# A change to a kernel

A Trainium2 kernel in raw Bass. Each change is traced through the code before it is run; then its result is given, and at the end why.

## The inputs

From the reference program:

~~~python
kernel_name = 'mk_metaformer_d2_conv_nhwc384_r4_db607d'
~~~

The reference program's inputs, by name, type and shape:

~~~text
x: float32 [16, 16, 16, 96]
L0_conv_qkv_w: float32 [288, 96]
L0_conv_qkv_b: float32 [288]
L0_conv_proj_w: float32 [96, 96]
L0_conv_proj_b: float32 [96]
L0_conv_logit_scale: float32 [12, 1, 1]
L0_conv_cpb_w1: float32 [128, 2]
L0_conv_cpb_b1: float32 [128]
L0_conv_cpb_w2: float32 [12, 128]
L0_ffn_W1: float32 [384, 96]
L0_ffn_b1: float32 [384]
L0_ffn_W2: float32 [96, 384]
L0_ffn_b2: float32 [96]
L1_conv_w_q: float32 [96, 96]
L1_conv_b_q: float32 [96]
L1_conv_w_off0: float32 [3, 3, 16, 96]
L1_conv_b_off0: float32 [96]
L1_conv_ln_g: float32 [96]
L1_conv_ln_b: float32 [96]
L1_conv_w_offp: float32 [16, 2]
L1_conv_w_k: float32 [96, 96]
L1_conv_b_k: float32 [96]
L1_conv_w_v: float32 [96, 96]
L1_conv_b_v: float32 [96]
L1_conv_w_o: float32 [96, 96]
L1_conv_b_o: float32 [96]
L1_ffn_gate_w: float32 [96, 4]
L1_ffn_gate_b: float32 [4]
L1_ffn_w1: float32 [4, 96, 384]
L1_ffn_b1: float32 [4, 384]
L1_ffn_w2: float32 [4, 384, 96]
L1_ffn_b2: float32 [4, 96]
~~~

## The kernel

This version passes the check below. Parts that the changes do not touch are left out, as marked.

~~~python
from contextlib import ExitStack
import concourse.bass as bass
from concourse import mybir
F32 = mybir.dt.float32
BF16 = mybir.dt.bfloat16
I32 = mybir.dt.int32
ALU = mybir.AluOpType
ACT = mybir.ActivationFunctionType
AX = mybir.AxisListType
RMAX = bass.bass_isa.ReduceOp.max
P = 128
IMAGES = 16
SIDE = 16
TOK = SIDE * SIDE
TILES = TOK // P
C = 96
HEADS = 12
HD = C // HEADS
PAIRS = HEADS // 2
SLOT = 64
SPLIT = 6 * HD
MASKROWS = 5
MAXCOL = SPLIT + MASKROWS
FULL = MAXCOL + 3
WIN = 64
# ... lines 26 to 33 left out
DG = 6
GC = C // DG
# ... lines 36 to 48 stand in the diff
        def sb(name, shape, dt=F32):
            return ctx.enter_context(nc.sbuf_tensor(name, shape, dt))
        ident = sb("ident", [P, P])
# ... lines 52 to 76 left out
        wkv = sb("wkv", [P, 2 * C])
        wo = sb("wo", [P, C])
        wg = sb("wg", [P, EXPERTS])
# ... lines 80 to 113 left out
        xraw = sb("xraw", [P, TILES, C])
        xin = sb("xin", [P, TILES, C])
        xres = sb("xres", [P, TILES, C])
# ... lines 117 to 119 left out
        b_xn = sb("b_xn", [P, TILES, C])
        f_xnt = sb("f_xnt", [P, TOK])
        b_xnt = sb("b_xnt", [P, TOK])
        xst = sb("xst", [P, TOK])
# ... lines 124 to 133 left out
        va = sb("va", [P, TILES, HEADS, 32])
        nm = sb("nm", [P, TILES, 2, PAIRS])
        nmr = sb("nmr", [P, TILES, 2, PAIRS])
        prob = sb("prob", [P, 4, 2, TOK])
        ot = sb("ot", [P, 3, TOK])
        rec = sb("rec", [P, TILES, HEADS])
        on = sb("on", [P, TILES, C])
        ont = sb("ont", [P, TOK])
        hb = sb("hb", [P, 3, MT, TOK])
        ycl = sb("ycl", [C, TOK])
        qpad = sb("qpad", [P, 3, SIDE + 2, SIDE])
        tn = sb("tn", [P, TILES, C])
        tnt = sb("tnt", [P, TOK])
        th = sb("th", [C, 2, TOK])
        hat = sb("hat", [C, 2, TOK])
        xz = sb("xz", [P, TILES, DG // 2, 2, 2 * GC])
# ... lines 150 to 155 stand in the diff
        eq = sb("eq", [P, TILES, EXPERTS, EXPERTS])
        acc = sb("acc", [P, TILES, C])
        ps = ctx.enter_context(nc.psum_tensor("ps", [P, 8, 512], F32))
        def bank_bf(b):
# ... lines 160 to 170 stand in the diff
            def __init__(self, name, n):
                self.sem = ctx.enter_context(nc.semaphore(name))
# ... lines 173 to 176 left out
        def signals(prefix, owner, **counts):
            for k, n in counts.items():
                made[prefix + k] = (Signal(prefix + k, n), owner)
        def plain_sem(name):
# ... lines 181 to 186 stand in the diff
        setup_pe = plain_sem("setup_pe")
        setup_act = plain_sem("setup_act")
        gam = [plain_sem(f"gamma{n}") for n in range(2)]
        gam_all = [plain_sem(f"gamma_all{n}") for n in range(2)]
        gam_ready = [plain_sem(f"gamma_ready{n}") for n in range(2)]
        own_sems = {k: plain_sem(k) for k in ("dve_first", "dve_mid", "dve_last", "dve_sample", "pool_split")}
        signals("a_", "sp", x_in=48, x1_out=48)
        signals("a_", "dve", var=1, xn=1, qk=2, nm=2, prob=2, on=2, x1=1, var2=1, xn2=1, gm=1)
        signals("a_", "pool", rstd=1, va=1, split=1, rstd2=1)
        signals("a_", "act", xnt=1, sq=2, qkv_sb=2, v=1, copies=1, qt_sb=2, kt_sb=2, q2t_sb=2, exp=2, ot=1, ont=1,
                x2t_sb=1, y1_sb=1)
        signals("a_", "pe", xt=1, qkv=2, qt=2, kt=2, s=2, q2t=2, st=2, pv=1, otr=2, ontp=1, proj=1,
                x2t=1, y1=1)
# ... lines 200 to 212 stand in the diff
        def waits(eng, prefix, i):
            def w(name, k):
                sig = made[prefix + name][0]
                eng.wait_ge(sig.sem, sig.at(i, k))
            return w
# ... lines 218 to 221 left out
        settled = {k: plain_sem("settled_" + k) for k in ("sp", "pool", "pe")}
        def settle(eng, who):
            eng.sem_inc(settled[who], 1)
# ... lines 225 to 230 left out
        def run_pass(eng, order, behind, **parts):
            last = max(behind.values())
            def turn(j, there):
                turn_of(order, {c: p(j - behind[c]) for c, p in parts.items() if there(behind[c])})
            for j in range(1, last + 1):
                turn(j, lambda n: n < j)
            with eng.Fori(last + 1, IMAGES + 1) as j:
                turn(j, lambda n: True)
            for j in range(IMAGES + 1, IMAGES + last + 1):
                turn(j, lambda n: j - n <= IMAGES)
        def kept(i, k=0):
            return slots(i)[:, TILES * C * k:TILES * C * (k + 1)].rearrange("p (t c) -> p t c", c=C)
        def queries_keys(i):
            return slots(i)[:, TILES * C:3 * TILES * C].rearrange("p (n c) -> p n c", c=HD)
        def slots(i):
            return y1all[:, bass.ds(i - 1, 1)].rearrange("p a m n -> p (a m n)")
        class Own:
            def __init__(self, eng, sem):
                self.eng, self.sem, self.n = eng, own_sems[sem], 0
                eng.sem_clear(self.sem)
            def mark(self, ins):
                ins.then_inc(self.sem, 1)
                self.n += 1
                return self.n
            def wait(self, n):
                self.eng.wait_ge(self.sem, n)
            def link(self, ins):
                self.wait(self.mark(ins))
# ... lines 259 to 264 left out
        def _(sp):
            prime(sp, "sp")
            for t, name in loads:
                sp.dma_start(t[:], A[name]).then_inc(weights_in, 16)
            sp.wait_ge(setup_act, 2)
            sp.dma_start(bt_dram, bt_sb[:, :]).then_inc(bt_dma, 16)
            sp.wait_ge(bt_dma, 16)
            for rj in range(8):
                src = bass.AP(bt_dram.tensor, bt_dram.offset + rj * 15, [[1, 8], [REL, HEADS], [1, 7 * 15 + 8]])
                sp.dma_start(ebraw[rj * 8:rj * 8 + 8, :, 0:7 * 15 + 8], src).then_inc(bt_dma, 16)
            sp.wait_ge(setup_dve, DSETUP)
            sp.wait_ge(setup_pool, PZERO)
            for k in range(3):
                for t in range(TILES):
                    sp.dma_start(bias3[k:k + 1, :, t, :], bpart[:, k, 0:EXPERTS * C].rearrange("p (h n) -> p h n", h=2)).then_inc(bias_dma, 16)
                sp.dma_start(cbias3[k:k + 1, :], bpart[:, k, EXPERTS * C:]).then_inc(bias_dma, 16)
            cut = TOK - SHIFT * SIDE - P
            def shifted(i):
                base = (i - 1) * TOK
# ... lines 284 to 286 left out
            def project_a(i):
                w = waits(sp, "a_", i)
                w("xn", 0)
                settle(sp, "sp")
                for rows_, t, part in shifted(i):
                    sp.dma_start(xin[part, t, :], A["x"][rows_, :]).then_inc(S("a_x_in"), 16)
# ... lines 293 to 300 left out
            def finish_a(i):
                w = waits(sp, "a_", i)
# ... lines 303 to 305 left out
                settle(sp, "sp")
                for rows_, t, part in shifted(i):
                    sp.dma_start(x1_dram[rows_, :], xres[part, t, :]).then_inc(S("a_x1_out"), 16)
                for _ in range(ORDER_A.count("f") - 2):
# ... lines 310 to 325 stand in the diff
                for axis in range(2):
                    sp.dma_start(hat_dram[axis].rearrange("r g q -> g r q"), hat[:, axis, :]).then_inc(S("c_hat_out"), 16)
                w("xst", 0)
# ... lines 329 to 346 stand in the diff
                    yield
            def experts_c(i):
                w = waits(sp, "c_", i)
                base = (i - 1) * TOK
                for _ in range(ORDER_C.count("e") - 1):
                    yield
                w("acc", 2)
# ... lines 354 to 360 stand in the diff
            g = nc.gpsimd
            prime(pool, "pool")
# ... lines 363 to 385 left out
            def power(half, ready):
                n = norms[half]
                g.tensor_tensor(n["rstd"][:], n["veps"][:], neghalf[:, 0:TILES], ALU.pow).then_inc(S(ready), 1)
            def values_in(w, values, ready):
                w("pv", 0)
                w("v", 1)
                settle(pool, "pool")
                g.tensor_copy(va[:, :, :, 0:HD], values).then_inc(ready, 1)
            def split(own, src, ready):
                st = stack[:].rearrange("p a t h c -> p (a t h) c")
# ... lines 396 to 406 left out
                g.tensor_copy(st[:, half[1], HD * 3:HD * 4], rs[:, half[1]]).then_inc(ready, 1)
# ... lines 408 to 423 left out
            def attend_a(i):
                values_in(waits(pool, "a_", i), v_new[:], S("a_va"))
# ... lines 426 to 435 left out
            run_pass(pool, ORDER_A, BEHIND_A, p=project_a, r=split_a, a=attend_a, f=finish_a)
            pool.wait_ge(gam[0], 1)
            g.partition_all_reduce(ggall[:, 0], gg[:, 0], P, RMAX).then_inc(gam_all[0], 1)
            pool.wait_ge(gam[1], 1)
# ... lines 440 to 447 stand in the diff
                w("var", 1)
                power("p", "c_rstd")
# ... lines 450 to 458 left out
                w("xst", 0)
                w("xn", 1)
                settle(pool, "pool")
                for odd in range(2):
                    ins = g.tensor_copy(xz[:, :, :, odd, GC * odd:GC * odd + GC],
# ... lines 464 to 500 stand in the diff
            v = nc.vector
            prime(dve, "dve")
# ... lines 503 to 525 left out
            for g in range(GROUPS):
                v.tensor_scalar(w1s[0:C, g1 * g:g1 * (g + 1)], w1[:, g1 * g:g1 * (g + 1)], wmean[0:C, 0, g:g + 1], None, ALU.subtract).then_inc(setup_dve, 1)
                v.tensor_scalar(w2s[:, :, gw * g:gw * (g + 1)], w2[:, :, gw * g:gw * (g + 1)], wmean[:, 1, g:g + 1], None, ALU.subtract).then_inc(setup_dve, 1)
# ... lines 529 to 538 left out
            def norm(half, own, srcs, eps, ready):
                n = norms[half]
                for t in range(TILES):
                    own.mark(v.bn_stats(n["stats"][:, t, :], srcs[t]))
                own.wait(own.n)
                for t in range(TILES):
                    own.mark(v.bn_aggr(n["mv"][:, t, :], n["stats"][:, t, :]))
                own.wait(own.n)
                v.tensor_scalar(n["veps"][:], n["mv"][:, :, 1], eps, None, ALU.add).then_inc(S(ready), 1)
            def normed(half, dst, srcs):
                n = norms[half]
                for t in range(TILES):
                    ins = v.tensor_scalar(dst[:, t, :], srcs[t], n["mv"][:, t, 0:1], n["rstd"][:, t:t + 1], ALU.subtract, ALU.mult)
                return ins
            def both(v_):
                return [v_[:, t, :] for t in range(TILES)]
            def negmax_parts(own, ts):
                part = lambda k: stack[:, 0, ts, :, MAXCOL + k].rearrange("p t (b a) -> p t a b", a=2)
# ... lines 557 to 642 left out
            def gammas(n, gm, qs):
# ... lines 644 to 650 left out
                v.tensor_copy(qs[:, 0:QIMG].rearrange("p (g n) -> p g n", n=GIMG),
                              gs[:, n].to_broadcast([P, GROUPS, GIMG])).then_inc(gam_ready[n], 1)
                dve.wait_ge(gam_ready[n], 1)
            dve.wait_ge(S("a_gm"), IMAGES + 1)
# ... lines 655 to 657 left out
            for n in range(QIMG + BLAG):
# ... lines 659 to 664 left out
                if n >= BLAG:
                    w("y2_sb", n - BLAG + 1)
                    v.tensor_reduce(gm2[0:C, n - BLAG:n - BLAG + 1], y2all[:, n - BLAG, :],
                                    AX.X, ALU.max, apply_absolute_value=True).then_inc(S("b_gm"), 1)
            dve.wait_ge(S("b_gm"), 2 * QIMG)
            gammas(1, gm2, qs2)
            def offsets_c(i):
                w = waits(dve, "c_", i)
# ... lines 673 to 675 left out
                v.tensor_scalar(ycl[:], ycl[:], -LIM, None, ALU.max).then_inc(S("c_ycl"), 1)
# ... lines 677 to 679 left out
                v.tensor_tensor(xin[:], xraw[:], tiles(0, C), ALU.add).then_inc(S("c_xadd"), 1)
# ... lines 681 to 686 left out
                normed("p", f_xn, both(xin)).then_inc(S("c_xn"), 1)
# ... lines 688 to 696 left out
                row = lambda x: x[:, :].rearrange("p (a c) -> p a c", a=1).to_broadcast([P, TILES, C])
                own.link(v.tensor_tensor(tn[:], tn[:], row(lng), ALU.mult))
                v.tensor_tensor(tn[:], tn[:], row(lnb), ALU.add).then_inc(S("c_cn"), 1)
# ... lines 700 to 702 left out
                w("hat_out", 0)
                w("tanh", 1)
                flat = lambda x: x[:].rearrange("p a n -> p (a n)")
                own.link(v.scalar_tensor_tensor(flat(th), flat(th), SIDE / 2.0, flat(posc), ALU.mult, ALU.add))
                own.link(v.scalar_tensor_tensor(flat(hat), flat(th), -1.0, flat(th), ALU.mult, ALU.min))
# ... lines 708 to 770 stand in the diff
                    mine = sc[:, t, :].to_broadcast([P, EXPERTS, EXPERTS])
                    own.mark(v.tensor_tensor(gt[:, t], other, mine, ALU.is_gt))
# ... lines 773 to 779 left out
                own.link(v.tensor_reduce(eq[:, :, :, 0], gt[:], AX.X, ALU.add))
                own.link(v.tensor_scalar(eq[:, :, :, 0], eq[:, :, :, 0], 1.5, None, ALU.is_lt))
                own.link(v.tensor_tensor(sc[:], sc[:], eq[:, :, :, 0], ALU.mult))
                yield
                own.link(v.tensor_reduce(scs[:], sc[:], AX.X, ALU.add))
# ... lines 785 to 791 stand in the diff
                        w("out", 0)
                    w("y", half + 1)
                    for e in range(2):
                        src = acc if half or e else xres
                        for t in range(TILES):
                            ins = v.scalar_tensor_tensor(acc[:, t, :], tiles(7, 2 * C)[:, t, C * e:C * e + C],
                                                         sc[:, t, 2 * half + e:2 * half + e + 1], src[:, t, :], ALU.mult, ALU.add)
                            if e == 0:
                                own.mark(ins)
                        if e == 0:
                            own.wait(own.n)
# ... lines 803 to 812 stand in the diff
            prime(act, "act")
# ... lines 814 to 838 left out
            def turned(w, sig, k, x, t, bank):
                w(sig, k)
                return a.copy(stackt[:, x, :, P * t:P * t + P], bank_bf(bank))
            def project_a(i):
# ... lines 843 to 845 left out
                a.copy(f_xnt[0:C, :], ps[0:C, 0, 0:TOK]).then_inc(S("a_xnt"), 1)
# ... lines 847 to 849 left out
                for t in range(TILES):
                    w("qkv", t + 1)
                    a.activation(sq[:, t].rearrange("p a h c -> p (a h c)"), ps[:, t, 0:2 * C], ACT.Square).then_inc(S("a_sq"), 1)
                    a.copy(qkv_sb[:, t, :], ps[:, t, 0:3 * C]).then_inc(S("a_qkv_sb"), 1)
                yield
                yield
            def split_a(i):
# ... lines 857 to 859 left out
                a.copy(v_new[:].rearrange("p t h c -> p t (h c)"), qkv_sb[:, :, 2 * C:3 * C]).then_inc(S("a_v"), 1)
# ... lines 861 to 865 left out
            def attend_a(i):
                w = waits(act, "a_", i)
                for t in range(TILES):
                    turned(w, "qt", t + 1, 0, t, 2 + 2 * t).then_inc(S("a_qt_sb"), 1)
                    turned(w, "kt", t + 1, 1, t, 3 + 2 * t).then_inc(S("a_kt_sb"), 1)
                yield
                yield
                for t in range(TILES):
                    turned(w, "q2t", t + 1, 0, t, 2 + 2 * t).then_inc(S("a_q2t_sb"), 1)
# ... lines 875 to 887 left out
            def finish_a(i):
# ... lines 889 to 891 left out
                a.copy(ont[0:C, :], ps[0:C, 6, 0:TOK]).then_inc(S("a_ont"), 1)
# ... lines 893 to 895 left out
                a.copy(b_xnt[0:C, :], ps[0:C, 6, 0:TOK]).then_inc(S("a_x2t_sb"), 1)
# ... lines 897 to 917 left out
            def offsets_c(i):
                w = waits(act, "c_", i)
# ... lines 920 to 922 left out
                a.copy(f_xnt[0:C, :], ps[0:C, 0, 0:TOK]).then_inc(S("c_xnt"), 1)
# ... lines 924 to 926 left out
                qc = ps[0:C, 0, 0:TOK].rearrange("p (r c) -> p r c", c=SIDE)
                a.copy(qpad[0:C, 0, 1:1 + SIDE, 1:SIDE], qc[:, :, 0:SIDE - 1])
                a.copy(qpad[0:C, 1, 1:1 + SIDE, :], qc)
                a.copy(qpad[0:C, 2, 1:1 + SIDE, 0:SIDE - 1], qc[:, :, 1:SIDE]).then_inc(S("c_qpad"), 1)
                a.copy(kept(i, 1), ps[:, 0, TOK:TOK + TILES * C].rearrange("p (t c) -> p t c", c=C)).then_inc(S("c_q_new"), 1)
# ... lines 932 to 939 left out
                a.copy(tnt[0:C, :], ps[0:C, 0, 0:TOK]).then_inc(S("c_tnt"), 1)
                yield
                w("offs", 1)
                a.activation(th[:].rearrange("p a n -> p (a n)"), ps[0:C, 0, :], ACT.Tanh).then_inc(S("c_tanh"), 1)
# ... lines 944 to 982 stand in the diff
                    a.activation(prob[:, u % 4].rearrange("p b n -> p (b n)"), ps[:, 4 + u % 2, :], ACT.Exp,
# ... lines 984 to 1006 stand in the diff
                        w("h1", 2 * e + k + 1)
                        a.activation(hb[:, e % 2].rearrange("p m n -> p (m n)")[:, 2 * TOK * k:2 * TOK * k + n_], ps[:, 6, 0:n_],
                                     ACT.Gelu).then_inc(S("c_h"), 1)
                        yield
# ... lines 1011 to 1017 stand in the diff
            prime(pe, "pe")
            def mm(o, l, r, start=True, stop=True):
                return m.matmul(o, l, r, start=start, stop=stop)
            def turn(bank, x, t):
                for b in range(PAIRS):
                    ins = m.transpose(bank_bf(bank)[:, b, :], stack[:, x, t].rearrange("p h c -> p (h c)")[:, P * b:P * b + P], identb[:])
                return ins
            def cols(t):
                return slice(P * t, P * t + P)
# ... lines 1027 to 1029 left out
            mm(ps[0:C, 0, 0:GROUPS], onesm[0:C, 0:C], wsum[0:C, :]).then_inc(setup_pe, 1)
            pe.wait_ge(setup_dve, 8)
            mm(ps[:, 0, 0:GROUPS], onesm[:, :], wsum[:, :]).then_inc(setup_pe, 1)
            mm(ps[:, 1, 0:REL], cpb_w1[:], table[:]).then_inc(setup_pe, 1)
            pe.wait_ge(setup_act, 1)
            mm(ps[0:HEADS, 2, 0:REL], cpb_w2[:], hid_t[:]).then_inc(setup_pe, 1)
# ... lines 1036 to 1045 left out
            def project_a(i):
# ... lines 1047 to 1055 left out
                for t in range(TILES):
                    mm(ps[:, t, 0:3 * C], f_xnt[:, cols(t)], wqkv[:]).then_inc(S("a_qkv"), 1)
# ... lines 1058 to 1062 left out
            def attend_a(i):
# ... lines 1064 to 1067 left out
                for t in range(TILES):
                    turn(2 + 2 * t, 0, t).then_inc(S("a_qt"), 1)
                    turn(3 + 2 * t, 1, t).then_inc(S("a_kt"), 1)
# ... lines 1071 to 1099 left out
                for t in range(TILES):
                    w("prob", t + 1)
                    settle(pe, "pe")
                    for h in range(HEADS):
                        for k in range(2):
                            at = (h % 2) * PAIRS * WIN + (h // 2) * WIN
                            to = (3 * t + h // 4) * WIN
# ... lines 1107 to 1149 left out
            def offsets_c(i):
                w = waits(pe, "c_", i)
# ... lines 1152 to 1164 left out
                mm(ps[0:C, 0, 0:TOK], wq[:], f_xnt[:]).then_inc(S("c_qc"), 1)
# ... lines 1166 to 1188 left out
                w("tnt", 1)
                for k in range(2):
                    ins = mm(ps[0:C, 0, TOK * k:TOK * k + TOK], woffp[:, k, :], tnt[:])
                ins.then_inc(S("c_offs"), 1)
# ... lines 1193 to 1281 stand in the diff
                for t in range(TILES):
                    for s in range(3):
# ... lines 1284 to 1321 stand in the diff
                        for k in range(MT):
                            ins = mm(tiles(7, 2 * C)[:, t, C * (e % 2):C * (e % 2) + C], hb[:, e % 2, k, cols(t)], we2[:, e, k, :],
# ... lines 1324 to 1330 left out
                for e in range(1, EXPERTS):
# ... lines 1332 to 1334 left out
                    yield
                    up(e, 1)
# ... lines 1337 to 1343 stand in the diff
    c["ident"] = np.eye(P, dtype=np.float32)
    perm = np.zeros((P, P), np.float32)
# ... lines 1346 to 1377 left out
def _layout(a):
    import numpy as np
    row = lambda v: np.asarray(v).reshape(1, -1)
# ... lines 1381 to 1398 left out
    w0 = np.asarray(a["L1_conv_w_off0"]).reshape(9, GC, C)
    wc = np.zeros((C, 9, C), w0.dtype)
    wp = np.asarray(a["L1_conv_w_offp"])
    wf = np.zeros((C, 2, C), wp.dtype)
# ... lines 1403 to 1410 stand in the diff
    L["wkv"] = full(np.concatenate([a["L1_conv_w_k"], a["L1_conv_w_v"]], 1),
                   np.concatenate([row(a["L1_conv_b_k"]), row(a["L1_conv_b_v"])], 1))
    L["wo"] = full(a["L1_conv_w_o"], row(a["L1_conv_b_o"]))
    L["wg"] = full(a["L1_ffn_gate_w"], row(a["L1_ffn_gate_b"]))
# ... lines 1415 to 1435 left out
~~~

## The check

Each version is built for the chip and then run in the instruction-level simulator with its race detector on. The run must end, and the outputs must be finite and agree with the reference within bounds. A version can fail by a data race, a semaphore race, a deadlock, NaN or inf, wrong values, a read of memory that it has not written, or a refusal by the build. The simulator fills memory that was never written with NaN and refuses most reads of bytes that still belong to an earlier tile.

## Change 1, to the kernel above

~~~diff
--- before.py
+++ after.py
@@ -36,13 +36,13 @@
 EXPERTS = 4
 REL = 15 * 15
 SHIFT = 4
-ORDER_A = "afafpfaafprfrarpp"
-ORDER_C = "eeeoeeosaeaasaseeeoaaeeeaooseoeaokokkeaeassaaooaaoaoao"
+ORDER_A = "apfaffapfrarpfapr"
+ORDER_C = "eeeeeeeeeeeeaaaaaaaaaaaakkkbbbbbbbbbsssssssssoooooooooooo"
 HBUFS = 3
 YBANKS = 4
 BLAG = 2
 BEHIND_A = dict(p=0, r=1, a=2, f=3)
-BEHIND_C = dict(o=0, s=1, k=2, a=3, e=4)
+BEHIND_C = dict(o=0, s=1, k=2, b=2, a=3, e=4)
 def build_program(nc, A, out):
     ctx = ExitStack()
     with ctx:
@@ -150,6 +150,7 @@
         haty = sb("haty", [P, TILES, DG, TOK])
         hatx = sb("hatx", [P, DG, TOK])
         sc = sb("sc", [P, TILES, EXPERTS])
+        gl = sb("gl", [P, TILES, EXPERTS])
         scm = sb("scm", [P, TILES])
         scs = sb("scs", [P, TILES])
         gt = sb("gt", [P, TILES, EXPERTS, EXPERTS])
@@ -160,11 +161,9 @@
             return ps[:, b, 0:384].bitcast(BF16).rearrange("p (a c) -> p a c", c=P)
         def tile_probs(t):
             return prob[:, 2 * t:2 * t + 2].rearrange("p a b c -> p (a b c)")[:, 0:HEADS * WIN]
-        def score_bank(n):
-            return 2 if n % 2 else 4
         def tiles(b, n):
             return ps[:, b, 0:TILES * n].rearrange("p (t c) -> p t c", c=n)
-        x1_dram = nc.dram_tensor("x1_scratch", [IMAGES * TOK, C], F32).ap()
+        x1_dram = nc.dram_tensor("x1_scratch", [(IMAGES + 1) * TOK, C], F32).ap()
         hat_dram = nc.dram_tensor("hat_scratch", [2, SIDE, DG, TOK], F32).ap()
         bt_dram = nc.dram_tensor("bt_scratch", [HEADS, REL], F32).ap()
         class Signal:
@@ -181,6 +180,7 @@
             return ctx.enter_context(nc.semaphore(name))
         weights_in = plain_sem("weights_in")
         bt_dma = plain_sem("bt_dma")
+        spare_out = plain_sem("spare_out")
         bias_dma = plain_sem("bias_dma")
         setup_dve = plain_sem("setup_dve")
         setup_pool = plain_sem("setup_pool")
@@ -200,13 +200,13 @@
         signals("b_", "dve", cl=QIMG, gm=QIMG)
         signals("b_", "act", h=QIMG, y2_sb=QIMG)
         signals("b_", "pe", y2=QIMG)
-        signals("c_", "sp", x_in=16, hat_out=32, hat_in=48, out=16)
-        signals("c_", "dve", ycl=1, xadd=1, var=1, xn=1, cvar=1, cn=1, hat=1, mul=4, nm=12, parts=1,
+        signals("c_", "sp", x_in=16, hat_out=32, hat_in0=48, hat_in1=48, out=16)
+        signals("c_", "dve", ycl=1, xadd=1, var=1, xn=1, cvar=1, cn=1, hat=1, mul=DG, nm=12, parts=1,
                 on=2, x3=1, var3=1, xn3=1, gsub=1, acc=2)
-        signals("c_", "pool", rstd=1, crstd=1, xz=1, pmul=2, va=1, split=1, rstd3=1)
-        signals("c_", "act", xnt=1, qpad=1, q_new=1, cg=1, tnt=1, tanh=1, xst_sb=1, k_sb=1, v=1,
+        signals("c_", "pool", rstd=1, crstd=1, xz=1, va=1, split=1, rstd3=1)
+        signals("c_", "act", xnt=1, qpad=1, q_new=1, cg=1, tnt=1, tanh=1, xst_sb=1, kv_sb=2,
                 copies=1, qt_sb=2, kt_sb=2, q2t_sb=2, exp=12, ot=3, ont=1, x3t_sb=1, gexp=1, h=8)
-        signals("c_", "pe", yt=1, xt=1, qc=1, q=1, conv=1, tt=1, offs=1, xst=1, kv=1,
+        signals("c_", "pe", yt=1, xt=1, qc=1, q=1, conv=1, tt=1, offs=1, xst=1, kv=2,
                 qt=2, kt=2, s=12, q2t=2, st=12, pv=12, otr=2, ontp=1, proj=1, x3t=1, gate=1, h1=8, y=2)
         def S(name):
             return made[name][0].sem
@@ -310,16 +310,17 @@
                     yield
             run_pass(sp, ORDER_A, BEHIND_A, p=project_a, r=split_a, a=attend_a, f=finish_a)
             sp.wait_ge(S("a_x1_out"), (IMAGES + 1) * 48)
+            sp.dma_start(x1_dram[IMAGES * TOK:, :].rearrange("(t p) c -> p t c", p=P), xres[:, :, :]).then_inc(spare_out, 16)
+            sp.wait_ge(spare_out, 16)
             sp.wait_ge(gam_ready[1], 1)
+            sp.dma_start(xraw[:, :, :], x1_dram[0:TOK, :].rearrange("(t p) c -> p t c", p=P)).then_inc(S("c_x_in"), 16)
             def offsets_c(i):
                 w = waits(sp, "c_", i)
-                base = (i - 1) * TOK
-                w("xadd", 0)
+                yield
+                w("xadd", 1)
                 settle(sp, "sp")
-                sp.dma_start(xraw[:, :, :], x1_dram[bass.ds(base, TOK), :].rearrange("(t p) c -> p t c", p=P)).then_inc(S("c_x_in"), 16)
-                yield
-                yield
-                for _ in range(ORDER_C.count("o") - 3):
+                sp.dma_start(xraw[:, :, :], x1_dram[bass.ds(i * TOK, TOK), :].rearrange("(t p) c -> p t c", p=P)).then_inc(S("c_x_in"), 16)
+                for _ in range(ORDER_C.count("o") - 2):
                     yield
                 w("hat", 1)
                 settle(sp, "sp")
@@ -329,18 +330,23 @@
                 settle(sp, "sp")
                 w("hat_out", 32)
                 settle(sp, "sp")
-                row = DG * TOK
-                src = bass.AP(hat_dram.tensor, hat_dram.offset + SIDE * row, [[0, SIDE // 2], [row, SIDE], [1, row]])
-                sp.dma_start(hatx[:].rearrange("p g q -> p (g q)"), src).then_inc(S("c_hat_in"), 16)
-                for t in range(TILES):
-                    src = bass.AP(hat_dram.tensor, hat_dram.offset + t * (SIDE // 2) * row, [[row, SIDE // 2], [0, SIDE], [1, row]])
-                    sp.dma_start(haty[:, t].rearrange("p g q -> p (g q)"), src).then_inc(S("c_hat_in"), 16)
+                row, part = DG * TOK, DG // 2 * TOK
+                for odd in range(2):
+                    gs_ = slice(odd * DG // 2, (odd + 1) * DG // 2)
+                    src = bass.AP(hat_dram.tensor, hat_dram.offset + SIDE * row + odd * part, [[0, SIDE // 2], [row, SIDE], [1, part]])
+                    sp.dma_start(hatx[:, gs_].rearrange("p g q -> p (g q)"), src).then_inc(S("c_hat_in%d" % odd), 16)
+                    for t in range(TILES):
+                        src = bass.AP(hat_dram.tensor, hat_dram.offset + t * (SIDE // 2) * row + odd * part, [[row, SIDE // 2], [0, SIDE], [1, part]])
+                        sp.dma_start(haty[:, t, gs_].rearrange("p g q -> p (g q)"), src).then_inc(S("c_hat_in%d" % odd), 16)
                 yield
             def sample_c(i):
                 for _ in range(ORDER_C.count("s")):
                     yield
             def split_c(i):
-                for _ in range(3):
+                for _ in range(ORDER_C.count("k")):
+                    yield
+            def scores_c(i):
+                for _ in range(ORDER_C.count("b")):
                     yield
             def attend_c(i):
                 for _ in range(ORDER_C.count("a")):
@@ -354,7 +360,7 @@
                 settle(sp, "sp")
                 sp.dma_start(out[bass.ds(base, TOK), :].rearrange("(t p) c -> p t c", p=P), acc[:, :, :]).then_inc(S("c_out"), 16)
                 yield
-            run_pass(sp, ORDER_C, BEHIND_C, o=offsets_c, s=sample_c, k=split_c, a=attend_c, e=experts_c)
+            run_pass(sp, ORDER_C, BEHIND_C, o=offsets_c, s=sample_c, k=split_c, b=scores_c, a=attend_c, e=experts_c)
             sp.wait_ge(S("c_out"), (IMAGES + 1) * 16)
         @block.gpsimd
         def _(pool):
@@ -440,8 +446,6 @@
             g.partition_all_reduce(ggall[:, 1], gg[:, 1], P, RMAX).then_inc(gam_all[1], 1)
             g.memset(stack[:, :, :, :, SPLIT:MAXCOL], 0.0).then_inc(setup_pool, 1)
             pool.wait_ge(setup_pool, PSETUP + 1)
-            def weights(g_):
-                return haty[:, :, g_, :], hatx[:, g_:g_ + 1, :].to_broadcast([P, TILES, TOK])
             def offsets_c(i):
                 w = waits(pool, "c_", i)
                 yield
@@ -464,37 +468,37 @@
                                         f_xn[:].rearrange("p t (b a k) -> p t b a k", a=2, k=GC)[:, :, :, odd, :])
                 ins.then_inc(S("c_xz"), 1)
                 yield
-                yield
             def sample_c(i):
-                w = waits(pool, "c_", i)
-                w("hat_in", 48)
-                for g_ in (1, 3):
-                    y, x = weights(g_)
-                    g.tensor_tensor(y, y, x, ALU.mult).then_inc(S("c_pmul"), 1)
-                    yield
-                for _ in range(ORDER_C.count("s") - 2):
+                for _ in range(ORDER_C.count("s")):
                     yield
             def split_c(i):
                 w = waits(pool, "c_", i)
                 own = Own(pool, "pool_split")
-                w("k_sb", 1)
+                w("kv_sb", 2)
                 w("q_new", 1)
                 w("q2t", 0)
                 settle(pool, "pool")
                 yield from split(own, queries_keys(i), S("c_split"))
                 yield
+            def scores_c(i):
+                for _ in range(ORDER_C.count("b")):
+                    yield
             def attend_c(i):
-                values_in(waits(pool, "c_", i), kept(i, 3).rearrange("p t (h c) -> p t h c", c=HD), S("c_va"))
-                for _ in range(16):
-                    yield
-            def experts_c(i):
                 w = waits(pool, "c_", i)
-                yield
+                w("pv", 0)
+                w("kv_sb", 2)
+                settle(pool, "pool")
+                g.tensor_copy(va[:, :, :, 0:HD], kept(i, 3).rearrange("p t (h c) -> p t h c", c=HD)).then_inc(S("c_va"), 1)
+                for _ in range(9):
+                    yield
                 w("var3", 1)
                 power("s", "c_rstd3")
-                for _ in range(15):
-                    yield
-            run_pass(pool, ORDER_C, BEHIND_C, o=offsets_c, s=sample_c, k=split_c, a=attend_c, e=experts_c)
+                for _ in range(ORDER_C.count("a") - 9):
+                    yield
+            def experts_c(i):
+                for _ in range(ORDER_C.count("e")):
+                    yield
+            run_pass(pool, ORDER_C, BEHIND_C, o=offsets_c, s=sample_c, k=split_c, b=scores_c, a=attend_c, e=experts_c)
         @block.vector
         def _(dve):
             import math
@@ -708,63 +712,66 @@
                 v.tensor_scalar(flat(hat), flat(hat), 1.0, 0.0, ALU.add, ALU.max).then_inc(S("c_hat"), 1)
                 yield
                 yield
-                yield
             def sample_c(i):
                 w = waits(dve, "c_", i)
-                w("hat_in", 48)
-                for g in (0, 2, 4, 5):
+                for g in range(DG):
+                    if g % 3 == 0:
+                        w("hat_in%d" % (g // 3), 48)
                     x = hatx[:, g:g + 1, :].to_broadcast([P, TILES, TOK])
                     v.tensor_tensor(haty[:, :, g, :], haty[:, :, g, :], x, ALU.mult).then_inc(S("c_mul"), 1)
                     yield
-                for _ in range(ORDER_C.count("s") - 4):
+                for _ in range(ORDER_C.count("s") - DG):
                     yield
             def split_c(i):
-                for _ in range(3):
-                    yield
-            def attend_c(i):
+                for _ in range(ORDER_C.count("k")):
+                    yield
+            def scores_c(i):
                 w = waits(dve, "c_", i)
                 own = Own(dve, "dve_mid")
+                yield
                 yield
                 for u in range(12):
                     t, pq, a = u // 6, u // 2 % 3, u % 2
                     w("s", u + 1)
-                    v.tensor_reduce(nm[:, t, a, 2 * pq:2 * pq + 2], ps[:, score_bank(u // 2) + a, :].rearrange("p (b n) -> p b n", n=TOK),
+                    v.tensor_reduce(nm[:, t, a, 2 * pq:2 * pq + 2], ps[:, 2 + a, :].rearrange("p (b n) -> p b n", n=TOK),
                                     AX.X, ALU.max, negate=True).then_inc(S("c_nm"), 1)
                     if a:
                         yield
                 w("nm", 12)
                 negmax_parts(own, slice(0, TILES)).then_inc(S("c_parts"), 1)
                 yield
-                for u in range(6):
-                    yield
-                yield
+            def attend_c(i):
+                w = waits(dve, "c_", i)
+                own = Own(dve, "dve_last")
+                for _ in range(7):
+                    yield
                 w("ontp", 0)
                 for t in range(TILES):
                     w("otr", t + 1)
                     divide(own, t, 4 + t).then_inc(S("c_on"), 1)
                 yield
+                yield
+                w("proj", 1)
+                w("acc", -1)
+                v.tensor_tensor(xres[:], kept(i), tiles(5, C), ALU.add).then_inc(S("c_x3"), 1)
+                w("x3", 1)
+                norm("s", own, both(xres), 1e-5, "c_var3")
+                yield
+                w("rstd3", 1)
+                normed("s", b_xn, both(xres)).then_inc(S("c_xn3"), 1)
+                yield
+                w("gate", 1)
+                own.link(v.tensor_copy(gl[:], tiles(5, EXPERTS)))
+                own.link(v.tensor_reduce(scm[:], gl[:], AX.X, ALU.max))
+                v.tensor_tensor(gl[:], gl[:], scm[:].to_broadcast([P, TILES, EXPERTS]), ALU.subtract).then_inc(S("c_gsub"), 1)
+                yield
             def experts_c(i):
                 w = waits(dve, "c_", i)
-                own = Own(dve, "dve_last")
-                yield
-                w("proj", 1)
-                w("acc", 0)
-                v.tensor_tensor(xres[:], kept(i), tiles(7, C), ALU.add).then_inc(S("c_x3"), 1)
-                w("x3", 1)
-                norm("s", own, both(xres), 1e-5, "c_var3")
-                yield
-                w("rstd3", 1)
-                normed("s", b_xn, both(xres)).then_inc(S("c_xn3"), 1)
-                yield
-                w("gate", 1)
-                own.link(v.tensor_copy(sc[:], tiles(7, EXPERTS)))
-                own.link(v.tensor_reduce(scm[:], sc[:], AX.X, ALU.max))
-                v.tensor_tensor(sc[:], sc[:], scm[:].to_broadcast([P, TILES, EXPERTS]), ALU.subtract).then_inc(S("c_gsub"), 1)
-                yield
+                own = Own(dve, "dve_first")
                 w("gexp", 1)
-                own.link(v.tensor_reduce(scs[:], sc[:], AX.X, ALU.add))
+                own.link(v.tensor_reduce(scs[:], gl[:], AX.X, ALU.add))
                 own.link(v.reciprocal(scs[:], scs[:]))
-                own.link(v.tensor_tensor(sc[:], sc[:], scs[:].to_broadcast([P, TILES, EXPERTS]), ALU.mult))
+                own.link(v.tensor_tensor(sc[:], gl[:], scs[:].to_broadcast([P, TILES, EXPERTS]), ALU.mult))
                 yield
                 for t in range(TILES):
                     other = sc[:, t:t + 1, :].to_broadcast([P, EXPERTS, EXPERTS])
@@ -785,7 +792,7 @@
                 own.link(v.tensor_scalar(scs[:], scs[:], 1e-9, None, ALU.add))
                 own.link(v.reciprocal(scs[:], scs[:]))
                 own.link(v.tensor_tensor(sc[:], sc[:], scs[:].to_broadcast([P, TILES, EXPERTS]), ALU.mult))
-                for _ in range(3):
+                for _ in range(4):
                     yield
                 for half in range(2):
                     if half == 0:
@@ -803,10 +810,10 @@
                     ins.then_inc(S("c_acc"), 1)
                     if half == 0:
                         w("acc", 1)
-                        for _ in range(5):
+                        for _ in range(ORDER_C.count("e") - 8):
                             yield
                 yield
-            run_pass(dve, ORDER_C, BEHIND_C, o=offsets_c, s=sample_c, k=split_c, a=attend_c, e=experts_c)
+            run_pass(dve, ORDER_C, BEHIND_C, o=offsets_c, s=sample_c, k=split_c, b=scores_c, a=attend_c, e=experts_c)
         @block.scalar
         def _(act):
             a = nc.scalar
@@ -944,39 +951,45 @@
                 yield
                 yield
                 yield
-                yield
             def sample_c(i):
                 w = waits(act, "c_", i)
-                for _ in range(ORDER_C.count("s") - 2):
+                for _ in range(7):
                     yield
                 w("xst", 1)
                 a.copy(xst[0:C, :], ps[0:C, 1, 0:TOK]).then_inc(S("c_xst_sb"), 1)
-                yield
-                w("kv", 1)
-                kv = tiles(1, 2 * C)
-                a.copy(kept(i, 2), kv[:, :, 0:C]).then_inc(S("c_k_sb"), 1)
-                a.copy(kept(i, 3), kv[:, :, C:2 * C]).then_inc(S("c_v"), 1)
-                yield
+                for t in range(TILES):
+                    w("kv", t + 1)
+                    a.copy(slots(i)[:, 2 * TILES * C:].rearrange("p (a t c) -> p t a c", a=2, c=C)[:, t],
+                           ps[:, 1, 0:2 * C].rearrange("p (a c) -> p a c", a=2)).then_inc(S("c_kv_sb"), 1)
+                    yield
             def split_c(i):
                 w = waits(act, "c_", i)
                 w("q2t", 0)
                 w("q_new", 1)
-                w("k_sb", 1)
+                w("kv_sb", 2)
                 copies(queries_keys(i), S("c_copies"))
-                for _ in range(3):
-                    yield
+                for _ in range(ORDER_C.count("k")):
+                    yield
+            def scores_c(i):
+                w = waits(act, "c_", i)
+                w("st", 0)
+                for t in range(TILES):
+                    turned(w, "qt", t + 1, 0, t, 2).then_inc(S("c_qt_sb"), 1)
+                    turned(w, "kt", t + 1, 1, t, 3).then_inc(S("c_kt_sb"), 1)
+                    yield
+                for _ in range(6):
+                    yield
+                for t in range(TILES):
+                    turned(w, "q2t", t + 1, 0, t, 2 + t).then_inc(S("c_q2t_sb"), 1)
+                yield
             def attend_c(i):
                 w = waits(act, "c_", i)
-                for t in range(TILES):
-                    turned(w, "qt", t + 1, 0, t, 2 + 2 * t).then_inc(S("c_qt_sb"), 1)
-                    turned(w, "kt", t + 1, 1, t, 3 + 2 * t).then_inc(S("c_kt_sb"), 1)
-                yield
-                for u in range(6):
-                    yield
-                for t in range(TILES):
-                    turned(w, "q2t", t + 1, 0, t, 2 + t).then_inc(S("c_q2t_sb"), 1)
-                yield
+                def values_out(s):
+                    w("pv", 4 * (s + 1))
+                    a.copy(ot[:, s, :], ps[:, 1, TOK:2 * TOK]).then_inc(S("c_ot"), 1)
                 for u in range(12):
+                    if u in (6, 10):
+                        values_out(u // 4 - 1)
                     w("st", u + 1)
                     if u >= 4:
                         w("pv", u - 3)
@@ -984,23 +997,22 @@
                                  scale=float(HD) ** -0.5).then_inc(S("c_exp"), 1)
                     if u % 2:
                         yield
-                for s in range(3):
-                    w("pv", (8, 8, 12)[s])
-                    a.copy(ot[:, s, :], ps[:, 2 + s // 2, TOK * (s % 2):TOK * (s % 2) + TOK]).then_inc(S("c_ot"), 1)
-                yield
+                values_out(2)
+                yield
+                yield
+                w("ontp", 1)
+                a.copy(ont[0:C, :], ps[0:C, 4, 0:TOK]).then_inc(S("c_ont"), 1)
+                yield
+                yield
+                w("x3t", 1)
+                w("h1", 0)
+                a.copy(b_xnt[0:C, :], ps[0:C, 4, 0:TOK]).then_inc(S("c_x3t_sb"), 1)
+                yield
+                w("gsub", 1)
+                a.activation(gl[:], gl[:], ACT.Exp).then_inc(S("c_gexp"), 1)
                 yield
             def experts_c(i):
                 w = waits(act, "c_", i)
-                w("ontp", 1)
-                a.copy(ont[0:C, :], ps[0:C, 6, 0:TOK]).then_inc(S("c_ont"), 1)
-                yield
-                yield
-                yield
-                w("x3t", 1)
-                a.copy(b_xnt[0:C, :], ps[0:C, 6, 0:TOK]).then_inc(S("c_x3t_sb"), 1)
-                w("gsub", 1)
-                a.activation(sc[:], sc[:], ACT.Exp).then_inc(S("c_gexp"), 1)
-                yield
                 for e in range(EXPERTS):
                     for k in range(2):
                         n_ = (2, 1)[k] * TOK
@@ -1011,7 +1023,7 @@
                         if e and k == 0:
                             yield
                 yield
-            run_pass(act, ORDER_C, BEHIND_C, o=offsets_c, s=sample_c, k=split_c, a=attend_c, e=experts_c)
+            run_pass(act, ORDER_C, BEHIND_C, o=offsets_c, s=sample_c, k=split_c, b=scores_c, a=attend_c, e=experts_c)
         @block.tensor
         def _(pe):
             m = nc.tensor
@@ -1193,89 +1205,95 @@
                 yield
                 yield
                 yield
-                yield
             def sample_c(i):
                 w = waits(pe, "c_", i)
-                yield
-                yield
-                yield
-                w("v", 0)
+                for _ in range(3):
+                    yield
+                w("kv_sb", 0)
                 w("xz", 1)
                 for odd in range(2):
-                    w("mul", (3, 4)[odd])
-                    if odd:
-                        w("pmul", 2)
+                    w("mul", 3 * (odd + 1))
                     settle(pe, "pe")
                     for t in range(TILES):
                         for b in range(DG // 2):
-                            ins = mm(ps[32 * b:32 * b + 32, 1, 0:TOK], xz[:, t, b, odd, :], haty[:, t, 2 * b + odd, :],
+                            ins = mm(ps[32 * b:32 * b + 32, 1, 0:TOK], xz[:, t, b, odd, :], haty[:, t, DG // 2 * odd + b, :],
                                      t == 0 and odd == 0, t == TILES - 1 and odd == 1)
                     if odd == 0:
-                        yield
+                        for _ in range(3):
+                            yield
                 ins.then_inc(S("c_xst"), 1)
                 yield
                 w("xst_sb", 1)
                 for t in range(TILES):
-                    ins = mm(tiles(1, 2 * C)[:, t, :], xst[:, cols(t)], wkv[:])
-                ins.then_inc(S("c_kv"), 1)
-                yield
+                    if t:
+                        w("kv_sb", t)
+                    mm(ps[:, 1, 0:2 * C], xst[:, cols(t)], wkv[:]).then_inc(S("c_kv"), 1)
+                    yield
             def split_c(i):
-                for _ in range(3):
-                    yield
-            def attend_c(i):
+                for _ in range(ORDER_C.count("k")):
+                    yield
+            def scores_c(i):
                 w = waits(pe, "c_", i)
                 w("split", 1)
                 w("copies", 1)
-                w("ot", 0)
-                w("on", 0)
-                for t in range(TILES):
-                    turn(2 + 2 * t, 0, t).then_inc(S("c_qt"), 1)
-                    turn(3 + 2 * t, 1, t).then_inc(S("c_kt"), 1)
-                yield
+                w("q2t_sb", 0)
+                for t in range(TILES):
+                    if t:
+                        w("qt_sb", t)
+                        w("kt_sb", t)
+                        settle(pe, "pe")
+                    turn(2, 0, t).then_inc(S("c_qt"), 1)
+                    turn(3, 1, t).then_inc(S("c_kt"), 1)
+                    yield
                 w("qt_sb", 2)
                 w("kt_sb", 2)
+                settle(pe, "pe")
                 for n in range(6):
                     t, pq = n // 3, n % 3
-                    if n >= 2:
-                        w("nm", 2 * (n - 1))
-                    for b in range(2):
-                        for a in range(2):
-                            r = slice(SLOT * a, SLOT * a + SPLIT)
-                            ins = mm(ps[:, score_bank(n) + a, TOK * b:TOK * b + TOK],
+                    for a in range(2):
+                        if n:
+                            w("nm", 2 * (n - 1) + a + 1)
+                        r = slice(SLOT * a, SLOT * a + SPLIT)
+                        for b in range(2):
+                            ins = mm(ps[:, 2 + a, TOK * b:TOK * b + TOK],
                                      stackt[r, 0, 2 * pq + b, cols(t)], stackt[r, 1, 2 * pq + b, :])
-                            if b:
-                                ins.then_inc(S("c_s"), 1)
+                        ins.then_inc(S("c_s"), 1)
                     yield
                 w("parts", 1)
                 for t in range(TILES):
                     turn(2 + t, 0, t).then_inc(S("c_q2t"), 1)
                 yield
-                w("q2t_sb", 2)
-                w("va", 1)
+            def attend_c(i):
+                w = waits(pe, "c_", i)
                 def values(n):
                     pq, k = n // 2, n % 2
+                    if k == 0:
+                        w("ot", pq)
+                    w("exp", 2 * n + 2)
+                    settle(pe, "pe")
                     for b in range(2):
                         for a in range(2):
                             h = 2 * b + a
-                            ins = mm(ps[32 * h:32 * h + 32, 2 + pq // 2, TOK * (pq % 2):TOK * (pq % 2) + TOK],
+                            ins = mm(ps[32 * h:32 * h + 32, 1, TOK:2 * TOK],
                                      va[:, k, 4 * pq + h, :], prob[:, (2 * n + a) % 4, b, :], k == 0, k == 1)
                             if b:
                                 ins.then_inc(S("c_pv"), 1)
+                w("q2t_sb", 2)
+                w("gsub", 0)
+                w("va", 1)
                 for n in range(6):
                     pq, k = n // 2, n % 2
-                    if n >= 1:
-                        w("exp", 2 * n)
-                    for b in range(2):
-                        for a in range(2):
-                            r = slice(SLOT * a, SLOT * a + FULL)
+                    for a in range(2):
+                        if n:
+                            w("exp", 2 * (n - 1) + a + 1)
+                        r = slice(SLOT * a, SLOT * a + FULL)
+                        for b in range(2):
                             ins = mm(ps[:, 4 + a, TOK * b:TOK * b + TOK],
                                      stackt[r, 1, 2 * pq + b, cols(k)], stackt[r, 0, 2 * pq + b, :])
-                            if b:
-                                ins.then_inc(S("c_st"), 1)
-                    if n >= 1:
+                        ins.then_inc(S("c_st"), 1)
+                    if n:
                         values(n - 1)
                     yield
-                w("exp", 12)
                 values(5)
                 yield
                 w("ot", 3)
@@ -1284,38 +1302,38 @@
                         ins = m.transpose(ps[:, 4 + t, cols(s)], ot[:, s, cols(t)], ident[:])
                     ins.then_inc(S("c_otr"), 1)
                 yield
+                w("on", 2)
+                for t in range(TILES):
+                    ins = m.transpose(ps[0:C, 4, cols(t)], on[:, t, :], ident[:])
+                ins.then_inc(S("c_ontp"), 1)
+                yield
+                w("ont", 1)
+                for t in range(TILES):
+                    ins = mm(tiles(5, C)[:, t, :], ont[:, cols(t)], wo[:])
+                ins.then_inc(S("c_proj"), 1)
+                yield
+                w("xn3", 1)
+                for t in range(TILES):
+                    ins = m.transpose(ps[0:C, 4, cols(t)], b_xn[:, t, :], ident[:])
+                ins.then_inc(S("c_x3t"), 1)
+                yield
+                w("x3t_sb", 1)
+                for t in range(TILES):
+                    ins = mm(tiles(5, EXPERTS)[:, t, :], b_xnt[:, cols(t)], wg[:])
+                ins.then_inc(S("c_gate"), 1)
+                yield
             def experts_c(i):
                 w = waits(pe, "c_", i)
-                w("acc", 0)
-                w("on", 2)
-                for t in range(TILES):
-                    ins = m.transpose(ps[0:C, 6, cols(t)], on[:, t, :], ident[:])
-                ins.then_inc(S("c_ontp"), 1)
-                yield
-                w("ont", 1)
-                for t in range(TILES):
-                    ins = mm(tiles(7, C)[:, t, :], ont[:, cols(t)], wo[:])
-                ins.then_inc(S("c_proj"), 1)
-                yield
-                w("xn3", 1)
-                for t in range(TILES):
-                    ins = m.transpose(ps[0:C, 6, cols(t)], b_xn[:, t, :], ident[:])
-                ins.then_inc(S("c_x3t"), 1)
-                yield
-                w("x3t_sb", 1)
-                for t in range(TILES):
-                    ins = mm(tiles(7, EXPERTS)[:, t, :], b_xnt[:, cols(t)], wg[:])
-                ins.then_inc(S("c_gate"), 1)
-                yield
                 def up(e, k):
-                    if e or k:
-                        w("h", 2 * e + k)
+                    if e == 0 and k == 0:
+                        w("x3t_sb", 1)
+                    w("h", 2 * e + k)
                     for m_ in (0, 1) if k == 0 else (2,):
                         ins = mm(ps[:, 6, TOK * (m_ % 2):TOK * (m_ % 2) + TOK], we1[:, e, cols(m_)], b_xnt[:])
                     ins.then_inc(S("c_h1"), 1)
                 def down(e):
                     if e % 2 == 0:
-                        w(*(("gsub", 1), ("acc", 1))[e // 2])
+                        w("acc", e // 2)
                         mm(ps[:, 7, 0:TILES * 2 * C], onesb[:], bias3[:, e // 2].rearrange("p t n -> p (t n)"), True, False)
                     w("h", 2 * e + 2)
                     for t in range(TILES):
@@ -1337,7 +1355,7 @@
                     yield
                 down(EXPERTS - 1)
                 yield
-            run_pass(pe, ORDER_C, BEHIND_C, o=offsets_c, s=sample_c, k=split_c, a=attend_c, e=experts_c)
+            run_pass(pe, ORDER_C, BEHIND_C, o=offsets_c, s=sample_c, k=split_c, b=scores_c, a=attend_c, e=experts_c)
 def _constants():
     import numpy as np
     c = {}
@@ -1403,8 +1421,10 @@
     for g in range(DG):
         s = slice(GC * g, GC * g + GC)
         wc[s, :, s] = w0[:, :, s].transpose(1, 0, 2)
-        wf[s, 0, s] = np.broadcast_to(wp[:, 0:1], (GC, SIDE))
-        wf[s, 1, s] = np.broadcast_to(wp[:, 1:2], (GC, SIDE))
+        place = g % 2 * (DG // 2) + g // 2
+        to = slice(SIDE * place, SIDE * place + SIDE)
+        wf[s, 0, to] = np.broadcast_to(wp[:, 0:1], (GC, SIDE))
+        wf[s, 1, to] = np.broadcast_to(wp[:, 1:2], (GC, SIDE))
     L["wconv"], L["woffp"] = full(wc), full(wf)
     L["lng"] = np.ascontiguousarray(np.broadcast_to(row(a["L1_conv_ln_g"]), (P, C)))
     L["lnb"] = np.ascontiguousarray(np.broadcast_to(row(a["L1_conv_ln_b"]), (P, C)))
~~~

### Trace

1. The hunks in order.
 - ORDER_A is permuted. ORDER_C becomes sequential blocks, and stage `b` is added.
 - New SBUF `gl`. `x1_dram` gains TOK rows, and `score_bank` goes.
 - Semaphores: `spare_out`; `c_hat_in` becomes `hat_in0/1`; `k_sb`, `v` become `kv_sb=2`; `kv=2`; `mul=DG`; `pmul` goes.
 - SP: xraw prefetch one image ahead; hat loads in halves.
 - Pool: multiplies dropped; `rstd3` moves into `attend_c`.
 - DVE, ACT, PE: scores use banks 2,3; st, otr, ontp, proj, x3t and gate use 4,5; pv uses bank 1 columns 256:512; kv uses bank 1, one tile at a time.
 - `_layout`: `wf` columns are permuted by `place`.

2. Do the yields fit the orders? ORDER_A keeps a=5, p=4, f=5, r=3. ORDER_C has e=12, a=12, k=3, b=9, s=9, o=12.
 - a: PE 6+1+1+4=12; DVE 7+1+1+1+1+1=12; ACT 6+2+2+1+1=12; Pool 9+3=12.
 - b: PE 2+6+1, DVE 2+6+1, ACT 2+6+1, each 9.
 - s: PE 3+3+1+2=9; ACT 7+2=9; DVE 6+3=9.
 - e: the old string holds 16; PE, ACT and DVE each lose 4 (DVE's 3 becomes 4 and its 5 becomes 4); SP and Pool follow the count.
 - o: 13 becomes 12, one yield off each engine, SP 1+10+1.
 The counts agree.

3. Does the prefetch wait rightly? `wait_ge(S("a_x1_out"), (IMAGES + 1) * 48)` shows one primed count. c_x_in starts at 16 and the preload makes it 32, the value for image 1. The load for image 2 waits `w("xadd", 1)`, so the DVE has read xraw. At i=16 rows 4096:4352 are read; the spare DMA wrote them from the full `xres`, and `spare_out` 16 is waited for before the loop. No unwritten read and no overrun.

4. Does the hat permutation agree at both ends? Group g goes to place (g%2)*3+g//2: groups 0,2,4 to 0,1,2 and 1,3,5 to 3,4,5. PE pairs `xz[:, t, b, odd, :]` (channel group 2b+odd) with `haty[:, t, DG // 2 * odd + b, :]`, place 3*odd+b. Both agree. The DMA source is offset by odd*768 elements, each row 768 long, into `gs_` of 3*256. Three DMAs of 16 give 48 per half; the DVE waits at g=0 and g=3, and PE waits mul 3 and 6. `posc`'s contents are left out; it would have to vary by group to matter.

5. Can hat_out of image i overwrite `hat_dram` while hat_in of i-1 still reads? SP waits `w("hat", 1)`; the DVE emits that in o(i), after s(i-1), which waited 48 on both halves. haty itself is protected by `w("xst", 0)`, since xst follows all six multiplies.

6. Is bank 1 safe under its three users? xst waits `kv_sb` 0, so the previous image's copies are done. kv t=0 waits `xst_sb`; kv t=1 waits `kv_sb` 1. pv of a(j-3) precedes s(j-1) on PE, and `w("ot", 3)` before otr means ACT has read it. In the other direction, the second kv copy of s(j-1) against pv in the next turn: values(0) waits `exp` 2, which ACT raises after that copy; the Trainium skill calls ScalarE's queue strict FIFO. The accumulation flags, which clear a bank per quadrant, never meet an open group there because PE's blocks do not interleave.

7. Does the pv loop deadlock? st n=0 is free; st n=1 needs exp 1, 2. values(0) needs exp 2, values(1) exp 4. ACT u=4,5 need pv 1, 2. At u=6 `values_out(0)` needs pv 4, met; ot becomes 1. values(2) needs ot 1 and exp 6, both met. At u=10 `values_out(1)` needs pv 8, from values(3), which needs exp 8: met. values(4) takes ot 2 and exp 10; values(5) takes exp 12; `values_out(2)` takes pv 12. prob[u%4] is rewritten only after pv u-3. The loop ends.

8. Do scores on banks 2,3 close? The first turn waits `q2t_sb` 0. t=1 waits qt_sb 1 and kt_sb 1. Score n waits `nm` 2(n-1)+a+1, the read of bank 2+a. q2t waits `parts`, which waits nm 12. stackt is rewritten only after ACT's `w("st", 0)`, all st of the previous image. stack is refilled after `w("q2t", 0)`.

9. Do banks 4,5 close between images? st begins after `w("gsub", 0)`; gsub follows gate, the DVE's read of bank 5, and gate follows x3t_sb, ACT's read of bank 4. Inside an image: otr after ot 3; ontp after on 2; proj after ont; x3t after xn3, which follows x3's read of bank 5; gate after x3t_sb. Each pair is ordered.

10. Moved experts state. ACT writes b_xnt after `w("h1", 0)`, the last up of image i-1. `xres` is rewritten after acc -1, value 2i-1, the first half of i-1. gl is exponentiated after gsub and read after gexp; the next write is later on the same DVE, behind the `own.link` waits on those reads. sc now lives only in e. down(0) waits acc 0, since bank 7 no longer holds the gate.

11. Is `Own(dve, "dve_first")` in experts a clash? The name offsets_c uses is left out. If it is the same, e ends before o begins in each turn, and the printed marks in e are waited for. The blocks make sharing sequential.

12. Could the sequential blocks cycle? Turn j needs from other stages only earlier turns' results or earlier blocks: va needs kv_sb of two turns back, split needs last turn's kv, gexp comes from last turn's a, xst(i-1) precedes o(i). Pool's `var3` wait in a is met by DVE's a. No cycle appears.

13. ORDER_A: the stages belong to four different images and keep their inner order. Most of their waits are left out, so this is the open part; the printed ones are per-signal counts.

14. Every printed conflict is closed. The riskiest new access is pv in bank 1 beside kv, closed by `w("exp", 2 * n + 2)` and `w("ot", 3)`. The forecast is a pass, with the permuted ORDER_A as the chief doubt.

Verdict before the run: it passes the check (chance of passing: 80 in 100).

### Result

The version passed the check.

## Why change 1 passed

A near version produced NaN or inf:

~~~text
NonfiniteError: x1_scratch has 24576 nan elements, 100%
~~~

From that version to this one:

~~~diff
--- before.py
+++ after.py
@@ -181,4 +181,5 @@
         weights_in = plain_sem("weights_in")
         bt_dma = plain_sem("bt_dma")
+        spare_out = plain_sem("spare_out")
         bias_dma = plain_sem("bias_dma")
         setup_dve = plain_sem("setup_dve")
@@ -310,4 +311,6 @@
             run_pass(sp, ORDER_A, BEHIND_A, p=project_a, r=split_a, a=attend_a, f=finish_a)
             sp.wait_ge(S("a_x1_out"), (IMAGES + 1) * 48)
+            sp.dma_start(x1_dram[IMAGES * TOK:, :].rearrange("(t p) c -> p t c", p=P), xres[:, :, :]).then_inc(spare_out, 16)
+            sp.wait_ge(spare_out, 16)
             sp.wait_ge(gam_ready[1], 1)
             sp.dma_start(xraw[:, :, :], x1_dram[0:TOK, :].rearrange("(t p) c -> p t c", p=P)).then_inc(S("c_x_in"), 16)
~~~

The weakest place is the prefetch. In `offsets_c` SP now loads `x1_dram[bass.ds(i * TOK, TOK), :]`, one image ahead. At i = 16 that is rows 4096 to 4351, which lie past the sixteen images that pass A stores; `x1_dram` was enlarged to `(IMAGES + 1) * TOK` rows to hold them.

Enlarging gives the rows an address but no contents. The line that fills them is `sp.dma_start(x1_dram[IMAGES * TOK:, :]...xres[:, :, :]).then_inc(spare_out, 16)`, followed by `sp.wait_ge(spare_out, 16)` before any prefetch. The Trainium skill's DMA page says a DMA that reads what an earlier one wrote must wait for its completion semaphore; the same queue does not order them.

The near version lacks exactly this store, its wait and the semaphore. Its message counts 24576 NaN elements in `x1_scratch`, which is 256 × 96, one image: the spare rows, read unwritten. The check's rule that unwritten memory holds NaN decides it. The loaded values go into `xraw` for an image that never comes, so only defined bytes are needed.

The same wait keeps the DMA's read of `xres` ahead of pass C's rewrite, since image 1's `xraw` load is issued after it.

The trace in hindsight. The forecast was right. Step 3 decided it: it computed rows 4096:4352 at i=16, named the spare store from `xres` and noted that `spare_out` is awaited before the loop, which is what the near version lacks. 

Step 14 named the pv writes in bank 1 as riskiest; steps 6 and 7 closed those from printed lines. Step 4 left `posc`'s contents unseen, step 11 left unseen which semaphore the DVE's `offsets_c` uses, and step 13 left most of pass A's waits unseen. The pass settles these doubts for the simulator only; a chip run is not run.

To carry over. When a load is moved one iteration ahead, work out the address of the last trip's load and find both the store that fills those bytes and the wait between the two; a larger allocation alone does not write them.
